# A change to a kernel

A Trainium2 kernel in raw Bass. Each change is traced through the code before it is run; then its result is given, and at the end why.

## The inputs

From the reference program:

~~~python
kernel_name = 'mk_adaln_d1_jaxref_r8_1dbc68'
~~~

The reference program's inputs, by name, type and shape:

~~~text
L0_attn_x: float32 [8, 256, 128]
L0_attn_W_qkv: float32 [384, 128]
L0_attn_W_o: float32 [128, 128]
L0_ffn_gate_weight: float32 [8, 128]
L0_ffn_e_score_correction_bias: float32 [8]
L0_ffn_gate_proj: float32 [8, 64, 128]
L0_ffn_up_proj: float32 [8, 64, 128]
L0_ffn_down_proj: float32 [8, 128, 64]
L0_c: float32 [8, 128]
L0_wmod: float32 [128, 768]
~~~

## The kernel

This version passes the check below. Parts that the changes do not touch are left out, as marked.

~~~python
from contextlib import ExitStack
import numpy as np
import concourse.bass as bass
from concourse import mybir
ALU = mybir.AluOpType
ACT = mybir.ActivationFunctionType
AX = mybir.AxisListType
F32 = mybir.dt.float32
F32R = mybir.dt.float32r
BF16 = mybir.dt.bfloat16
B, S, D = 8, 256, 128
H, DH = 16, 8
KB = 32
NKB = S // KB
G = D // KB
NHG = H // G
PAIR = 2
NPAIR = NHG // PAIR
QT = 2
QBT = NKB // QT
CELLS = 3 * QBT
LIVE = CELLS - 1
PARTS = QT * NPAIR
NSRC = 128 // KB
VW = G * DH + G
VB = 2
BY_ROW = [[1, NKB], [NKB, KB]]
OP = 64
XBUF = 4
E, I = 8, 64
NT = S // 128
EI = E * I
NC_ = EI // 128
NG, GSZ = 4, 2
TOPK = TOPKG = 2
EPS = 1e-5
GATE_MIN = 0.25
MASKED = -1e30
BANK = 512
COMPARE_STEPS = 4 + 2 + 1 + 1
ROUTE = COMPARE_STEPS + 1 + 4
GPAD, EPAD = NG - 1, E - 1
MODS = 6
SA, CA, GA, SB, CB, GB = range(MODS)
C_ID = 0
C_MASK = C_ID + 128
C_NI = C_MASK + 2 * KB
C_ONES = C_NI + KB
C_REP = C_ONES + 128
C_DEN = C_REP + 128
C_HEAD = C_DEN + G
C_END = C_HEAD + G
# ... lines 53 to 66 left out
def live(t):
    return 1 if t == 0 else 0
def key_blocks(t):
    for kb in range(max(0, t * QBT - 1), min(NKB, (t + 1) * QBT + 1)):
        lo, hi = max(t * QBT, kb - 1), min((t + 1) * QBT - 1, kb + 1)
        yield kb, lo, hi
def cell(t, kb, q):
    return QBT * (kb - q + 1) + q - t * QBT
def view(ap, dims):
    return bass.AP(ap.tensor, ap.offset, [list(ap.ap[0])] + [list(d) for d in dims])
def program(nc, x, wqkv, wo, gate_w, bias, w_gu, w_down, c_t, wmod, consts, v_spill, out):
    with ExitStack() as ctx:
        def sb(name, shape, dt=F32):
            return ctx.enter_context(nc.sbuf_tensor(name, shape, dt))
        def sem(name):
            return ctx.enter_context(nc.semaphore(name))
        con = sb("con", [128, C_END])
        wqkv_sb, wo_sb = sb("wqkv_sb", [128, 3, D]), sb("wo_sb", [128, D])
# ... lines 85 to 91 left out
        mod = sb("mod", [128, MODS, B])
# ... lines 93 to 96 left out
        mask_bf = sb("mask_bf", [128, 2, KB], BF16)
        quad_ones = sb("quad_ones", [128, 128], F32R)
        minus_half = sb("minus_half", [128, NT])
        x_sb = sb("x_sb", [128, XBUF, NT, D])
        stats1, mv1 = sb("stats1", [128, NT, 6]), sb("mv1", [128, NT, 2])
        veps1, rstd1, negm1, shift1 = (sb(n, [128, NT]) for n in ("veps1", "rstd1", "negm1", "shift1"))
        xn1 = sb("xn1", [128, NT, D])
        h_t = sb("h_t", [128, S])
        q_sb = sb("q_sb", [128, S])
        k_bd = sb("k_bd", [128, NKB, G, KB])
        v_sb = sb("v_sb", [128, G, NT, NHG * DH])
# ... lines 108 to 136 left out
        ps = ctx.enter_context(nc.psum_tensor("ps", [128, 8, BANK], F32))
        OB, W0, W1, W2 = 4, 5, 6, 7
        c_loaded, mod1_loaded, mod_loaded, consts_loaded, qkv_loaded, w_loaded = (
            sem("c_loaded"), sem("mod1_loaded"), sem("mod_loaded"), sem("consts_loaded"), sem("qkv_loaded"),
            sem("w_loaded"))
        mod1_ready = sem("mod1_ready")
        zeroed, silu_step, mod_step, consts_made = sem("zeroed"), sem("silu_step"), sem("mod_step"), sem("consts_made")
        w_parts = sem("w_parts")
        dens_made, pads_made, earlier_beats = sem("dens_made"), sem("pads_made"), sem("earlier_beats")
        tanh_c_ready, mod_ps, gate_ps, gate_row_ready = (
            sem("tanh_c_ready"), sem("mod_ps"), sem("gate_ps"), sem("gate_row_ready"))
        x_loaded = [sem(f"x_loaded{k}") for k in range(XBUF)]
        out_stored, last_ready, last_actw_ready = sem("out_stored"), sem("last_ready"), sem("last_actw_ready")
        xt_ps, k_ps, qv_ps = sem("xt_ps"), sem("k_ps"), sem("qv_ps")
        scores_ps, shifted_ps, pv_ps = sem("scores_ps"), sem("shifted_ps"), sem("pv_ps")
        ot_ps, ont_ps, wo_ps = sem("ot_ps"), sem("ont_ps"), sem("wo_ps")
        h2t_ps, logits_ps, up_ps, actt_ps, down_ps = (
            sem("h2t_ps"), sem("logits_ps"), sem("up_ps"), sem("actt_ps"), sem("down_ps"))
        ln1_stat, ln1_var, xn1_ready = sem("ln1_stat"), sem("ln1_var"), sem("xn1_ready")
        blkmax_ready, rowmax_ready, shift_ready = sem("blkmax_ready"), sem("rowmax_ready"), sem("shift_ready")
        rden_ready, on_ready, x1_ready, ln2_stat, ln2_var, xn2_ready = (
            sem("rden_ready"), sem("on_ready"), sem("x1_ready"), sem("ln2_stat"), sem("ln2_var"), sem("xn2_ready"))
        route_step, cw_ready, gate_a_ready, act_ready, yg_ready = (
            sem("route_step"), sem("cw_ready"), sem("gate_a_ready"), sem("act_ready"), sem("yg_ready"))
        h_ready, q_ready, k_ready, probs_ready, o_ready, ont_ready = (
            sem("h_ready"), sem("q_ready"), sem("k_ready"), sem("probs_ready"), sem("o_ready"), sem("ont_ready"))
        v_kept, v_spilled, v_ready, h2_hi_ready = sem("v_kept"), sem("v_spilled"), sem("v_ready"), sem("h2_hi_ready")
        h2_ready, ex_ready, tanh_ready, actt_ready = (
            sem("h2_ready"), sem("ex_ready"), sem("tanh_ready"), sem("actt_ready"))
        eps1_step, rstd1_step, shift1_ready, eps2_step, rstd2_step, shift2_ready = (
            sem("eps1_step"), sem("rstd1_step"), sem("shift1_ready"), sem("eps2_step"), sem("rstd2_step"),
            sem("shift2_ready"))
        h2_lo_ready, wog_ready, actw_ready, out_ready = (
            sem("h2_lo_ready"), sem("wog_ready"), sem("actw_ready"), sem("out_ready"))
        def wait(eng, s, b, per, k):
            v = b * per + k
            if isinstance(v, int) and v <= 0:
                return
            eng.wait_ge(s, v)
        def steps(step):
            for i in range(B):
                step(i, i + 1 < B, i >= 1, i >= 2)
        ident = con[:, C_ID:C_ID + 128]
        def up_banks(b, t):
            return {(B - 2, 1): (0, 1), (B - 1, 0): (2, 3), (B - 1, 1): (0, 1)}.get((b, t), (W0, W1))
        def down_bank(b, t):
            return {B - 2: OB, B - 1: 2 + t}.get(b, W1)
        block = ctx.enter_context(nc.Block())
        @block.sync
        def _(sp):
            def load_x(b):
                wait(sp, x1_ready, b - XBUF, 1, 1)
                sp.dma_start(x_sb[:, b % XBUF], x[b].rearrange("(t p) d -> p t d", p=128)).then_inc(x_loaded[b % XBUF], 16)
            def store(b, tiles):
                src = out_sb if b < B - 1 else out_last
                sp.dma_start(out[b].rearrange("(t p) d -> p t d", p=128)[:, tiles], src[:, tiles])\
                  .then_inc(out_stored, 16)
            def place_values(b):
# ... lines 195 to 197 left out
                wait(sp, v_spilled, b, 16, 16)
                wait(sp, pv_ps, b - VB, PARTS, PARTS)
                for g in range(G):
                    sp.dma_start(v_bd[g * KB:(g + 1) * KB, b % VB, :, :, g * DH:(g + 1) * DH]
# ... lines 202 to 204 left out
            def step(i, pre, tail, ffn):
                if i + 3 < B:
                    load_x(i + 3)
                if pre:
                    place_values(i + 1)
                if ffn:
                    wait(sp, out_ready, i - 2, 1, 1)
                    store(i - 2, slice(0, NT))
            load_x(0)
            sp.dma_start(wm_sb[:, 0:2 * D], wmod[:, 0:2 * D]).then_inc(mod1_loaded, 16)
            sp.dma_start(con[:], consts).then_inc(consts_loaded, 16)
            sp.dma_start(wqkv_sb[:], wqkv).then_inc(qkv_loaded, 16)
            sp.dma_start(wm_sb[:, 2 * D:], wmod[:, 2 * D:]).then_inc(mod_loaded, 16)
            load_x(1)
            for dst, src in ((wo_sb, wo), (gw_sb, gate_w), (bias_sb, bias), (wgu_sb, w_gu), (wd_sb, w_down)):
                sp.dma_start(dst[:], src).then_inc(w_loaded, 16)
            load_x(2)
            sp.wait_ge(dens_made, 1)
            place_values(0)
            steps(step)
            sp.wait_ge(out_ready, B - 1)
            store(B - 2, slice(0, NT))
            for t in range(NT):
                sp.wait_ge(last_ready, t + 1)
                store(B - 1, slice(t, t + 1))
            sp.wait_ge(out_stored, 16 * (B - 1 + NT))
        @block.gpsimd
        def _(pool):
            def norm_scale(b, var, mv, veps, negm, step_done, rs, rs_done, used, sh, ready):
                wait(pool, var, b, NT, NT)
                nc.gpsimd.tensor_scalar(veps[:], mv[:, :, 1], EPS, None, ALU.add).then_inc(step_done, 1)
                wait(pool, ready, b, 1, 0)
# ... lines 237 to 242 left out
            def scale_x(b):
                norm_scale(b, ln1_var, mv1, veps1, negm1, eps1_step, rstd1, rstd1_step, xn1_ready, shift1, shift1_ready)
            def scale_wo(i):
                if i == 0:
                    pool.wait_ge(w_loaded, 5 * 16)
                pool.wait_ge(gate_row_ready, min(i // 2 + 1, 4))
                wait(pool, wo_ps, i, 1, 0)
                nc.gpsimd.tensor_tensor(wo_g[:], wo_sb[:], gate_row[:, i, 0, :], ALU.mult).then_inc(wog_ready, 1)
            def weigh_experts(b, t):
                wait(pool, cw_ready, b, 1, 1)
                wait(pool, act_ready, b, NT, t + 1)
                wait(pool, actt_ps, b, NT, 0)
                nc.gpsimd.tensor_tensor(
                    act_w[:, t, :].rearrange("p (e i) -> p e i", e=E),
                    act[:, t, :].rearrange("p (e i) -> p e i", e=E),
                    view(cw[:, t, :], [[1, E], [0, I]]), ALU.mult).then_inc(actw_ready, 1)
            def scale_x1(i):
                norm_scale(i, ln2_var, mv2, veps2, negm2, eps2_step, rstd2, rstd2_step, xn2_ready, shift2, shift2_ready)
            def low_part(i):
                wait(pool, h2_hi_ready, i, 1, 1)
                wait(pool, up_ps, i, NT, 0)
                nc.gpsimd.tensor_tensor(h2_lo[:], h2_t[:], h2_hi[:].bitcast(F32), ALU.subtract)\
                  .then_inc(h2_lo_ready, 1)
            def add_output(b):
                wait(pool, yg_ready, b, 1, 1)
                wait(pool, out_stored, b, 16, 0)
                nc.gpsimd.tensor_tensor(out_sb[:], y_g[:], x1[:, b % 2], ALU.add).then_inc(out_ready, 1)
            def step(i, pre, tail, ffn):
                if ffn:
                    weigh_experts(i - 2, 0)
                if tail:
                    scale_x1(i - 1)
                if ffn:
                    weigh_experts(i - 2, 1)
                if tail:
                    low_part(i - 1)
                if i + 2 < B:
                    scale_x(i + 2)
                if ffn:
                    add_output(i - 2)
                scale_wo(i)
            nc.gpsimd.memset(minus_half[:], -0.5).then_inc(zeroed, 1)
            nc.gpsimd.memset(v_bd[:], 0.0).then_inc(zeroed, 1)
            nc.gpsimd.memset(o_t[:], 0.0).then_inc(zeroed, 1)
            pool.wait_ge(zeroed, 3)
            scale_x(0)
            scale_x(1)
            steps(step)
            weigh_experts(B - 2, 0)
            scale_x1(B - 1)
            weigh_experts(B - 2, 1)
# ... lines 294 to 297 left out
        def _(act_e):
            def normalise(b, xs, rs, sh, sh_ready, xn, ready):
                wait(act_e, sh_ready, b, 1, 1)
                for t in range(NT):
                    nc.scalar.activation(xn[:, t, :], xs[:, t, :], ACT.Identity, scale=rs[:, t:t + 1],
                                         bias=sh[:, t:t + 1]).then_inc(ready, 1)
            def norm1_apply(b):
                wait(act_e, xt_ps, b, 1, 0)
                normalise(b, x_sb[:, b % XBUF], rstd1, shift1, shift1_ready, xn1, xn1_ready)
            def apply_norm2(i):
                wait(act_e, h2t_ps, i, 1, 0)
                normalise(i, x1[:, i % 2], rstd2, shift2, shift2_ready, xn2, xn2_ready)
            def modulate_x(b):
                wait(act_e, xt_ps, b, 1, 1)
                wait(act_e, qv_ps, b, 1, 0)
                nc.scalar.activation(view(h_t[:, 0:1], BY_ROW), ps[:, W0, 0:S], ACT.Identity, scale=mod[:, CA, b:b + 1],
                                     bias=mod[:, SA, b:b + 1]).then_inc(h_ready, 1)
            def keep_q(b):
                wait(act_e, qv_ps, b, 1, 1)
                wait(act_e, scores_ps, b, QT * NHG, 0)
                nc.scalar.activation(q_sb[:], view(ps[:, W0, 0:1], BY_ROW), ACT.Copy).then_inc(q_ready, 1)
            def keep_v(b):
                wait(act_e, qv_ps, b, 1, 1)
                wait(act_e, v_spilled, b, 16, 0)
                nc.scalar.activation(v_sb[:], view(ps[:, W0, S:S + 1], [[NHG * DH, G], [D, NT], [1, NHG * DH]]), ACT.Copy)\
                  .then_inc(v_kept, 1)
            def modulate_h2(i):
                wait(act_e, h2t_ps, i, 1, 1)
                wait(act_e, up_ps, i, NT, 0)
                nc.scalar.activation(h2_t[:], ps[:, W2, 0:S], ACT.Identity, scale=mod[:, CB, i:i + 1],
                                     bias=mod[:, SB, i:i + 1]).then_inc(h2_ready, 1)
            def high_part(i):
                wait(act_e, h2_ready, i, 1, 1)
                wait(act_e, up_ps, i, NT, 0)
                nc.scalar.activation(h2_hi[:], h2_t[:], ACT.Copy).then_inc(h2_hi_ready, 1)
            def route_input(i):
                wait(act_e, logits_ps, i, 1, 1)
                wait(act_e, route_step, i, ROUTE, 0)
                nc.scalar.activation(ex[:].rearrange("p t e -> p (t e)"), ps[:, W2, 0:NT * E], ACT.Exp,
                                     scale=-1.0).then_inc(ex_ready, 1)
            def keep_gates(part):
                wait(act_e, gate_ps, part, 1, 1)
                nc.scalar.activation(gate_row[:, 2 * part:2 * part + 2].rearrange("p b w d -> p (b w d)"),
                                     ps[:, W1, :], ACT.Copy).then_inc(gate_row_ready, 1)
            def split_weights():
                act_e.wait_ge(w_loaded, 5 * 16)
                nc.scalar.activation(w_hi[:].rearrange("p w e -> p (w e)"), wgu_sb[:].rearrange("p w e -> p (w e)"),
                                     ACT.Copy).then_inc(w_parts, 1)
            def keep_on(i):
                wait(act_e, ont_ps, i, 1, 1)
                nc.scalar.activation(on_t[:], ps[:, W2, 0:S], ACT.Copy).then_inc(ont_ready, 1)
            def exponentials(i, t, pair):
                part = t * NPAIR + pair + 1
                wait(act_e, shifted_ps, i, PARTS, part)
                wait(act_e, pv_ps, i - 1, PARTS, part)
                hgs, cols = slice(pair * PAIR, (pair + 1) * PAIR), slice(live(t) * KB, (live(t) + LIVE) * KB)
                nc.scalar.activation(probs[:, t, hgs, cols], ps[:, hgs, cols], ACT.Exp,
                                     scale=float(DH) ** -0.5).then_inc(probs_ready, 1)
            def keep_o(i):
                wait(act_e, pv_ps, i, PARTS, PARTS)
                wait(act_e, ot_ps, i, 1, 0)
                for p0 in (0, OP):
                    nc.scalar.activation(o_t[p0:p0 + VW].rearrange("p a q -> p (a q)"), ps[p0:p0 + VW, OB, :],
                                         ACT.Copy).then_inc(o_ready, 1)
            def tanh_gate(b, t):
                wait(act_e, up_ps, b, NT, t + 1)
                wait(act_e, gate_a_ready, b, NT, t)
                nc.scalar.activation(tanh_g[:], ps[:, up_banks(b, t)[0], :], ACT.Tanh, scale=0.5).then_inc(tanh_ready, 1)
            def keep_act_t(b, t):
                wait(act_e, actt_ps, b, NT, t + 1)
                nc.scalar.activation(act_t[:, t].rearrange("p c n -> p (c n)"), ps[:, W0 + t, :],
                                     ACT.Copy).then_inc(actt_ready, 1)
            def step(i, pre, tail, ffn):
                if tail:
                    keep_o(i - 1)
                if ffn:
                    tanh_gate(i - 2, 0)
                exponentials(i, 0, 0)
                if tail:
                    keep_on(i - 1)
                exponentials(i, 0, 1)
                if ffn:
                    tanh_gate(i - 2, 1)
                if tail:
                    apply_norm2(i - 1)
                    modulate_h2(i - 1)
                if ffn:
                    keep_act_t(i - 2, 0)
                    keep_act_t(i - 2, 1)
                if tail:
                    route_input(i - 1)
                if pre:
                    modulate_x(i + 1)
                if i < 2:
                    keep_gates(2 * i)
                if i == 0:
                    split_weights()
                if tail:
                    high_part(i - 1)
                exponentials(i, 1, 0)
                exponentials(i, 1, 1)
                if i < 2:
                    keep_gates(2 * i + 1)
                if pre:
                    keep_q(i + 1)
                    keep_v(i + 1)
                if i + 2 < B:
                    norm1_apply(i + 2)
            act_e.dma_start(ct_sb[:], c_t).then_inc(c_loaded, 16)
            nc.scalar.preload_act_table(ACT.Exp)
            act_e.wait_ge(c_loaded, 16)
            nc.scalar.activation(ct_t[:], ct_sb[:], ACT.Tanh, scale=0.5).then_inc(tanh_c_ready, 1)
            norm1_apply(0)
            act_e.wait_ge(mod1_ready, 2)
            modulate_x(0)
            act_e.wait_ge(zeroed, 3)
            keep_q(0)
            keep_v(0)
            norm1_apply(1)
            steps(step)
            keep_o(B - 1)
            tanh_gate(B - 2, 0)
            keep_on(B - 1)
# ... lines 421 to 432 left out
        def _(pe):
            def transpose_norm(b, bank, xn, ready, done):
                wait(pe, ready, b, NT, NT)
                for t in range(NT):
                    last = nc.tensor.transpose(ps[:, bank, t * 128:(t + 1) * 128], xn[:, t, :], ident)
                last.then_inc(done, 1)
            def transpose_x(b):
                wait(pe, actt_ready, b - 3, NT, 1)
                wait(pe, v_kept, b, 1, 0)
                transpose_norm(b, W0, xn1, xn1_ready, xt_ps)
            def project_qkv(b):
                wait(pe, h_ready, b, 1, 1)
                if b == 1:
                    pe.wait_ge(gate_row_ready, 2)
                wait(pe, ex_ready, b - 2, 1, 1)
                nc.tensor.matmul(ps[:, W2, 0:S], wqkv_sb[:, 1], h_t[:], start=True, stop=True).then_inc(k_ps, 1)
                nc.tensor.matmul(ps[:, W0, 0:S], wqkv_sb[:, 0], h_t[:], start=True, stop=True)
                for t in range(NT):
                    last = nc.tensor.matmul(ps[:, W0, S + t * D:S + (t + 1) * D], h_t[:, t * 128:(t + 1) * 128],
                                            wqkv_sb[:, 2], start=True, stop=True)
                last.then_inc(qv_ps, 1)
            def scores(i, t):
                if t == 0:
                    wait(pe, k_ready, i, 1, 1)
                    wait(pe, q_ready, i, 1, 1)
                wait(pe, probs_ready, i, PARTS, t * NPAIR)
# ... lines 459 to 473 left out
            def subtract_max(i, t, pair):
                wait(pe, shift_ready, i, PARTS, t * NPAIR + pair + 1)
                for hg in range(pair * PAIR, (pair + 1) * PAIR):
                    last = nc.tensor.matmul(ps[:, hg, 0:CELLS * KB], quad_ones[:],
                                            view(shift[:, hg, 0:1], [[0, 3], [1, QBT * KB]]),
                                            start=False, stop=True, skip_group_check=True)
                last.then_inc(shifted_ps, 1)
# ... lines 481 to 495 left out
            def logits(b):
                if b == 0:
                    pe.wait_ge(w_loaded, 5 * 16)
                wait(pe, h2_ready, b, 1, 1)
                for t in range(NT):
                    last = nc.tensor.matmul(ps[:, W2, t * E:(t + 1) * E], h2_t[:, t * 128:(t + 1) * 128],
                                            gw_sb[:], start=True, stop=True)
                last.then_inc(logits_ps, 1)
# ... lines 504 to 542 left out
            def down(b, t):
                wait(pe, actt_ready, b, NT, NT if b < B - 2 else t + 1)
                for c in range(NC_):
                    last = nc.tensor.matmul(ps[:, down_bank(b, t), t * D:(t + 1) * D], act_t[:, t, c, :],
                                            wd_sb[:, c, :], start=(c == 0), stop=(c == NC_ - 1))
                last.then_inc(down_ps, 1)
# ... lines 549 to 559 left out
            def transpose_on(i):
                wait(pe, on_ready, i, 1, 1)
                for t in range(NT):
                    last = nc.tensor.transpose(ps[:, W2, t * 128:(t + 1) * 128], o_n[:, t, :], ident)
                last.then_inc(ont_ps, 1)
            def output_projection(i):
                wait(pe, ont_ready, i, 1, 1)
                wait(pe, wog_ready, i, 1, 1)
                for t in range(NT):
                    last = nc.tensor.matmul(ps[:, W2, t * D:(t + 1) * D], on_t[:, t * 128:(t + 1) * 128],
                                            wo_g[:], start=True, stop=True)
                last.then_inc(wo_ps, 1)
            def transpose_x1(i):
                wait(pe, x1_ready, i, 1, 1)
                transpose_norm(i, W2, xn2, xn2_ready, h2t_ps)
            def modulation(js, bank):
                for j in js:
                    last = nc.tensor.matmul(ps[:, bank, j * B:(j + 1) * B], wm_sb[:, j * D:(j + 1) * D], silu_c[:],
                                            start=True, stop=True)
                last.then_inc(mod_ps, 1)
            def gates_part(part):
                if part == 0:
                    pe.wait_ge(mod_step, 6)
                if part > 0:
                    pe.wait_ge(gate_row_ready, part)
                for n in range(4):
                    last = nc.tensor.matmul(ps[:, W1, n * D:(n + 1) * D],
                                            view(gates[:, n % 2, 2 * part + n // 2:2 * part + n // 2 + 1], [[0, 128]]),
                                            ident, start=True, stop=True)
                last.then_inc(gate_ps, 1)
            def step(i, pre, tail, ffn):
                scores(i, 0)
                if i == 0:
                    pe.wait_ge(mod_loaded, 16)
                    modulation((GA, SB, CB, GB), W2)
                if tail:
                    weigh_values(i - 1, 1, 0)
                    weigh_values(i - 1, 1, 1)
                if ffn:
                    up(i - 2, 0)
                if tail:
                    transpose_o(i - 1)
                subtract_max(i, 0, 0)
                subtract_max(i, 0, 1)
                if tail:
                    transpose_on(i - 1)
                    output_projection(i - 1)
                if ffn:
                    up(i - 2, 1)
                scores(i, 1)
                weigh_values(i, 0, 0)
                weigh_values(i, 0, 1)
                if tail:
                    transpose_x1(i - 1)
                if ffn:
                    transpose_act(i - 2, 0)
                    transpose_act(i - 2, 1)
                if tail:
                    logits(i - 1)
                if pre:
                    transpose_x(i + 1)
                if i < 2:
                    gates_part(2 * i)
                subtract_max(i, 1, 0)
                subtract_max(i, 1, 1)
                if i < 2:
                    gates_part(2 * i + 1)
                if ffn:
                    down(i - 2, 0)
                if pre:
                    project_qkv(i + 1)
                if ffn:
                    down(i - 2, 1)
            pe.wait_ge(silu_step, 2)
            pe.wait_ge(mod1_loaded, 16)
            modulation((SA, CA), W1)
            pe.wait_ge(consts_loaded, 16)
            transpose_x(0)
            pe.wait_ge(qkv_loaded, 16)
            project_qkv(0)
            pe.wait_ge(consts_made, 4)
            pe.wait_ge(dens_made, 1)
            steps(step)
            weigh_values(B - 1, 1, 0)
            weigh_values(B - 1, 1, 1)
            up(B - 2, 0)
# ... lines 646 to 661 left out
        @block.vector
        def _(dve):
            def norm_stats(b, xs, stats, stat, mv, var, used):
                for t in range(NT):
                    nc.vector.bn_stats(stats[:, t, :], xs[:, t, :]).then_inc(stat, 1)
                wait(dve, stat, b, NT, NT)
                wait(dve, used, b, 1, 0)
                for t in range(NT):
                    nc.vector.bn_aggr(mv[:, t, :], stats[:, t, :]).then_inc(var, 1)
            def norm1(b):
                wait(dve, x_loaded[b % XBUF], b // XBUF, 16, 16)
                norm_stats(b, x_sb[:, b % XBUF], stats1, ln1_stat, mv1, ln1_var, rstd1_step)
            def keep_k(b):
                wait(dve, k_ps, b, 1, 1)
                wait(dve, scores_ps, b, QT * NHG, 0)
                nc.vector.tensor_tensor(k_bd[:], view(ps[:, W2, 0:1], [[1, NKB], [0, G], [NKB, KB]]),
                                        view(con[:, C_HEAD:C_HEAD + 1], [[0, NKB], [1, G], [0, KB]]),
                                        ALU.mult).then_inc(k_ready, 1)
            def block_max(i, t):
                wait(dve, scores_ps, i, QT * NHG, (t + 1) * NHG)
                wait(dve, rowmax_ready, i - 1, QT, t + 1)
                nc.vector.tensor_reduce(
                    blkmax[:, t, :, live(t):live(t) + LIVE],
                    view(ps[:, 0, live(t) * KB:live(t) * KB + 1], [[BANK, NHG], [KB, LIVE], [1, KB]]),
                    AX.X, ALU.max, apply_transpose=True).then_inc(blkmax_ready, 1)
# ... lines 687 to 767 left out
            def residual(i):
                wait(dve, wo_ps, i, 1, 1)
                wait(dve, out_ready, i - 2, 1, 1)
                nc.vector.tensor_tensor(x1[:, i % 2], ps[:, W2, 0:NT * D].rearrange("p (t d) -> p t d", t=NT),
                                        x_sb[:, i % XBUF], ALU.add).then_inc(x1_ready, 1)
            def norm2(i):
                wait(dve, x1_ready, i, 1, 1)
                norm_stats(i, x1[:, i % 2], stats2, ln2_stat, mv2, ln2_var, rstd2_step)
            def gate_output(b):
                wait(dve, down_ps, b, NT, NT)
                wait(dve, out_ready, b, 1, 0)
                nc.vector.tensor_tensor(
                    y_g[:], ps[:, down_bank(b, 0), 0:NT * D].rearrange("p (t d) -> p t d", t=NT),
                    view(gate_row[:, b, 1, :], [[0, NT], [1, D]]), ALU.mult).then_inc(yg_ready, 1)
            def finish_output(t):
                b = B - 1
                wait(dve, down_ps, b, NT, t + 1)
                nc.vector.tensor_tensor(y_last[:, t], ps[:, down_bank(b, t), t * D:(t + 1) * D],
                                        gate_row[:, b, 1, :], ALU.mult).then_inc(yg_ready, 1)
                dve.wait_ge(yg_ready, B + t)
                nc.vector.tensor_tensor(out_last[:, t], y_last[:, t], x1[:, b % 2, t], ALU.add)\
                  .then_inc(last_ready, 1)
            def split_low():
                dve.wait_ge(w_parts, 1)
                nc.vector.tensor_tensor(w_lo[:], wgu_sb[:], w_hi[:].bitcast(F32), ALU.subtract).then_inc(w_parts, 1)
            def finish_modulation():
                dve.wait_ge(mod_ps, 2)
                nc.vector.tensor_copy(mod[:, GA:].rearrange("p m b -> p (m b)"), ps[:, W2, GA * B:MODS * B])\
                  .then_inc(mod_step, 1)
                dve.wait_ge(mod_step, 1)
                nc.vector.tensor_scalar(mod[:, CB, :], mod[:, CB, :], 1.0, None, ALU.add).then_inc(mod_step, 1)
                nc.vector.tensor_scalar(gsign[:], mod[:, GA::3, :], 0.0, 2.0, ALU.is_ge, ALU.mult).then_inc(mod_step, 1)
                nc.vector.scalar_tensor_tensor(out=gabs[:], in0=mod[:, GA::3, :], scalar=-1.0, in1=mod[:, GA::3, :],
                                               op0=ALU.mult, op1=ALU.max).then_inc(mod_step, 1)
                dve.wait_ge(mod_step, 4)
                nc.vector.tensor_scalar(gsize[:], gabs[:], GATE_MIN, None, ALU.max).then_inc(mod_step, 1)
                dve.wait_ge(mod_step, 5)
                nc.vector.scalar_tensor_tensor(out=gates[:], in0=gsign[:], scalar=-1.0, in1=gsize[:],
                                               op0=ALU.add, op1=ALU.mult).then_inc(mod_step, 1)
            def step(i, pre, tail, ffn):
                block_max(i, 0)
                row_maximum(i, 0)
                if i == 0:
                    finish_modulation()
                if tail:
                    normalise_o(i - 1)
                if ffn:
                    activate(i - 2, 0)
                if tail:
                    residual(i - 1)
                    norm2(i - 1)
                if i + 2 < B:
                    norm1(i + 2)
                if ffn:
                    activate(i - 2, 1)
                block_max(i, 1)
                row_maximum(i, 1)
                if tail:
                    route_compare(i - 1)
                if pre:
                    keep_k(i + 1)
                if i == 0:
                    split_low()
                if ffn:
                    gate_output(i - 2)
                if tail:
                    route_weights(i - 1)
            dve.memset(blkmax[:], -3e38).then_inc(consts_made, 1)
            dve.memset(gsum[:], -3e38).then_inc(pads_made, 1)
            dve.memset(allowed[:], -3e38).then_inc(pads_made, 1)
            norm1(0)
            dve.wait_ge(tanh_c_ready, 1)
            nc.vector.scalar_tensor_tensor(out=silu2_c[:], in0=ct_t[:], scalar=1.0, in1=ct_sb[:],
                                           op0=ALU.add, op1=ALU.mult).then_inc(silu_step, 1)
            dve.wait_ge(silu_step, 1)
            nc.vector.tensor_scalar(silu_c[:], silu2_c[:], 0.5, None, ALU.mult).then_inc(silu_step, 1)
            dve.wait_ge(mod_ps, 1)
            nc.vector.tensor_copy(mod[:, SA, :], ps[:, W1, SA * B:(SA + 1) * B]).then_inc(mod1_ready, 1)
            nc.vector.tensor_scalar(mod[:, CA, :], ps[:, W1, CA * B:(CA + 1) * B], 1.0, None, ALU.add)\
              .then_inc(mod1_ready, 1)
            dve.wait_ge(consts_loaded, 16)
            nc.vector.tensor_copy(rep_bf[:], con[:, C_REP:C_REP + 128]).then_inc(consts_made, 1)
            nc.vector.tensor_copy(mask_bf[:].rearrange("p a q -> p (a q)"),
                                  con[:, C_MASK:C_MASK + 2 * KB]).then_inc(consts_made, 1)
            nc.vector.tensor_copy(quad_ones[:], con[:, C_ONES:C_ONES + 128]).then_inc(consts_made, 1)
            dve.wait_ge(zeroed, 3)
            nc.vector.tensor_copy(view(v_bd[:, 0, 0, 0, G * DH:G * DH + 1], [[VW, VB * NKB * NHG], [1, G]]),
                                  view(con[:, C_DEN:C_DEN + 1], [[0, VB * NKB * NHG], [1, G]])).then_inc(dens_made, 1)
            keep_k(0)
            norm1(1)
            steps(step)
            normalise_o(B - 1)
            activate(B - 2, 0)
# ... lines 861 to 878 left out
    up = lambda w: t(w.reshape(EI, D).T)
# ... lines 880 to 891 left out
def kernel(**inputs):
# ... lines 893 to 896 left out
    aps = {k: nc.dram_tensor(k, v.shape, F32, kind="ExternalInput").ap() for k, v in arrays.items()}
    out = nc.dram_tensor("out", (B, S, D), F32, kind="ExternalOutput").ap()
    v_spill = nc.dram_tensor("v_spill", (VB, G, S, NHG * DH), F32, kind="Internal").ap()
# ... lines 900 to 902 left out
~~~

## The check

Each version is built for the chip and then run in the instruction-level simulator with its race detector on. The run must end, and the outputs must be finite and agree with the reference within bounds. A version can fail by a data race, a semaphore race, a deadlock, NaN or inf, wrong values, a read of memory that it has not written, or a refusal by the build. The simulator fills memory that was never written with NaN and refuses most reads of bytes that still belong to an earlier tile. The race detector takes semaphore waits and drains, with what follows from them, as order. Queue order serves between TensorE's matmuls and transposes, except in the row-tile case below; on another engine it does not order a compute instruction's write after an earlier compute instruction's read, whatever the distance. It also counts as data races, when nothing orders them, two engines on one PSUM bank and 32-partition quadrant, reads included; two matmuls from different row tiles of one tiling mode into one bank and quadrant; and two Pool instructions in which different Q7 cores both read or both write the same 16 partitions, the cores being counted from each operand's start partition. A wait on an engine's compute instruction covers its earlier compute instructions. Most reads of SBUF or PSUM bytes last written under another tensor's name are refused, padding included.

## Change 1, to the kernel above

~~~diff
--- before.py
+++ after.py
@@ -97,6 +97,7 @@
         mask_bf = sb("mask_bf", [128, 2, KB], BF16)
         quad_ones = sb("quad_ones", [128, 128], F32R)
         minus_half = sb("minus_half", [128, NT])
+        idle_bf = sb("idle_bf", [128, BANK], BF16)
         x_sb = sb("x_sb", [128, XBUF, NT, D])
         stats1, mv1 = sb("stats1", [128, NT, 6]), sb("mv1", [128, NT, 2])
         veps1, rstd1, negm1, shift1 = (sb(n, [128, NT]) for n in ("veps1", "rstd1", "negm1", "shift1"))
@@ -143,11 +144,13 @@
         zeroed, silu_step, mod_step, consts_made = sem("zeroed"), sem("silu_step"), sem("mod_step"), sem("consts_made")
         w_parts = sem("w_parts")
         dens_made, pads_made, earlier_beats = sem("dens_made"), sem("pads_made"), sem("earlier_beats")
+        idle_made = sem("idle_made")
         tanh_c_ready, mod_ps, gate_ps, gate_row_ready = (
             sem("tanh_c_ready"), sem("mod_ps"), sem("gate_ps"), sem("gate_row_ready"))
         x_loaded = [sem(f"x_loaded{k}") for k in range(XBUF)]
         out_stored, last_ready, last_actw_ready = sem("out_stored"), sem("last_ready"), sem("last_actw_ready")
         xt_ps, k_ps, qv_ps = sem("xt_ps"), sem("k_ps"), sem("qv_ps")
+        q_ps = sem("q_ps")
         scores_ps, shifted_ps, pv_ps = sem("scores_ps"), sem("shifted_ps"), sem("pv_ps")
         ot_ps, ont_ps, wo_ps = sem("ot_ps"), sem("ont_ps"), sem("wo_ps")
         h2t_ps, logits_ps, up_ps, actt_ps, down_ps = (
@@ -174,11 +177,13 @@
                 return
             eng.wait_ge(s, v)
         def steps(step):
-            for i in range(B):
-                step(i, i + 1 < B, i >= 1, i >= 2)
+            for i in range(2, B):
+                step(i, i + 1 < B, True, True)
         ident = con[:, C_ID:C_ID + 128]
         def up_banks(b, t):
             return {(B - 2, 1): (0, 1), (B - 1, 0): (2, 3), (B - 1, 1): (0, 1)}.get((b, t), (W0, W1))
+        def v_bank(b):
+            return OB if b == 0 else W0
         def down_bank(b, t):
             return {B - 2: OB, B - 1: 2 + t}.get(b, W1)
         block = ctx.enter_context(nc.Block())
@@ -207,20 +212,23 @@
                     load_x(i + 3)
                 if pre:
                     place_values(i + 1)
-                if ffn:
-                    wait(sp, out_ready, i - 2, 1, 1)
-                    store(i - 2, slice(0, NT))
+                wait(sp, out_ready, i - 2, 1, 1)
+                store(i - 2, slice(0, NT))
             load_x(0)
             sp.dma_start(wm_sb[:, 0:2 * D], wmod[:, 0:2 * D]).then_inc(mod1_loaded, 16)
             sp.dma_start(con[:], consts).then_inc(consts_loaded, 16)
             sp.dma_start(wqkv_sb[:], wqkv).then_inc(qkv_loaded, 16)
+            load_x(1)
             sp.dma_start(wm_sb[:, 2 * D:], wmod[:, 2 * D:]).then_inc(mod_loaded, 16)
-            load_x(1)
             for dst, src in ((wo_sb, wo), (gw_sb, gate_w), (bias_sb, bias), (wgu_sb, w_gu), (wd_sb, w_down)):
                 sp.dma_start(dst[:], src).then_inc(w_loaded, 16)
             load_x(2)
+            load_x(3)
             sp.wait_ge(dens_made, 1)
             place_values(0)
+            place_values(1)
+            load_x(4)
+            place_values(2)
             steps(step)
             sp.wait_ge(out_ready, B - 1)
             store(B - 2, slice(0, NT))
@@ -267,19 +275,22 @@
                 wait(pool, yg_ready, b, 1, 1)
                 wait(pool, out_stored, b, 16, 0)
                 nc.gpsimd.tensor_tensor(out_sb[:], y_g[:], x1[:, b % 2], ALU.add).then_inc(out_ready, 1)
+            def first_step():
+                scale_x(2)
+                scale_wo(0)
+            def second_step():
+                scale_x(3)
+                scale_x1(0)
+                scale_wo(1)
+                low_part(0)
             def step(i, pre, tail, ffn):
-                if ffn:
-                    weigh_experts(i - 2, 0)
-                if tail:
-                    scale_x1(i - 1)
-                if ffn:
-                    weigh_experts(i - 2, 1)
-                if tail:
-                    low_part(i - 1)
+                weigh_experts(i - 2, 0)
+                scale_x1(i - 1)
+                weigh_experts(i - 2, 1)
+                low_part(i - 1)
                 if i + 2 < B:
                     scale_x(i + 2)
-                if ffn:
-                    add_output(i - 2)
+                add_output(i - 2)
                 scale_wo(i)
             nc.gpsimd.memset(minus_half[:], -0.5).then_inc(zeroed, 1)
             nc.gpsimd.memset(v_bd[:], 0.0).then_inc(zeroed, 1)
@@ -287,6 +298,8 @@
             pool.wait_ge(zeroed, 3)
             scale_x(0)
             scale_x(1)
+            first_step()
+            second_step()
             steps(step)
             weigh_experts(B - 2, 0)
             scale_x1(B - 1)
@@ -313,13 +326,13 @@
                 nc.scalar.activation(view(h_t[:, 0:1], BY_ROW), ps[:, W0, 0:S], ACT.Identity, scale=mod[:, CA, b:b + 1],
                                      bias=mod[:, SA, b:b + 1]).then_inc(h_ready, 1)
             def keep_q(b):
-                wait(act_e, qv_ps, b, 1, 1)
+                wait(act_e, q_ps if b in (0, 2) else qv_ps, b, 1, 1)
                 wait(act_e, scores_ps, b, QT * NHG, 0)
                 nc.scalar.activation(q_sb[:], view(ps[:, W0, 0:1], BY_ROW), ACT.Copy).then_inc(q_ready, 1)
             def keep_v(b):
                 wait(act_e, qv_ps, b, 1, 1)
                 wait(act_e, v_spilled, b, 16, 0)
-                nc.scalar.activation(v_sb[:], view(ps[:, W0, S:S + 1], [[NHG * DH, G], [D, NT], [1, NHG * DH]]), ACT.Copy)\
+                nc.scalar.activation(v_sb[:], view(ps[:, v_bank(b), S:S + 1], [[NHG * DH, G], [D, NT], [1, NHG * DH]]), ACT.Copy)\
                   .then_inc(v_kept, 1)
             def modulate_h2(i):
                 wait(act_e, h2t_ps, i, 1, 1)
@@ -367,37 +380,52 @@
                 wait(act_e, actt_ps, b, NT, t + 1)
                 nc.scalar.activation(act_t[:, t].rearrange("p c n -> p (c n)"), ps[:, W0 + t, :],
                                      ACT.Copy).then_inc(actt_ready, 1)
+            def first_step():
+                modulate_x(1)
+                exponentials(0, 0, 0)
+                exponentials(0, 0, 1)
+                keep_gates(0)
+                split_weights()
+                keep_q(1)
+                keep_v(1)
+                norm1_apply(2)
+                exponentials(0, 1, 0)
+                exponentials(0, 1, 1)
+            def second_step():
+                modulate_x(2)
+                keep_gates(1)
+                keep_o(0)
+                keep_gates(2)
+                exponentials(1, 0, 0)
+                keep_on(0)
+                exponentials(1, 0, 1)
+                apply_norm2(0)
+                keep_q(2)
+                modulate_h2(0)
+                high_part(0)
+                route_input(0)
+                exponentials(1, 1, 0)
+                exponentials(1, 1, 1)
+                keep_v(2)
+                keep_gates(3)
+                norm1_apply(3)
             def step(i, pre, tail, ffn):
-                if tail:
-                    keep_o(i - 1)
-                if ffn:
-                    tanh_gate(i - 2, 0)
+                keep_o(i - 1)
+                tanh_gate(i - 2, 0)
                 exponentials(i, 0, 0)
-                if tail:
-                    keep_on(i - 1)
+                keep_on(i - 1)
                 exponentials(i, 0, 1)
-                if ffn:
-                    tanh_gate(i - 2, 1)
-                if tail:
-                    apply_norm2(i - 1)
-                    modulate_h2(i - 1)
-                if ffn:
-                    keep_act_t(i - 2, 0)
-                    keep_act_t(i - 2, 1)
-                if tail:
-                    route_input(i - 1)
+                tanh_gate(i - 2, 1)
+                apply_norm2(i - 1)
+                modulate_h2(i - 1)
+                keep_act_t(i - 2, 0)
+                keep_act_t(i - 2, 1)
+                route_input(i - 1)
                 if pre:
                     modulate_x(i + 1)
-                if i < 2:
-                    keep_gates(2 * i)
-                if i == 0:
-                    split_weights()
-                if tail:
-                    high_part(i - 1)
+                high_part(i - 1)
                 exponentials(i, 1, 0)
                 exponentials(i, 1, 1)
-                if i < 2:
-                    keep_gates(2 * i + 1)
                 if pre:
                     keep_q(i + 1)
                     keep_v(i + 1)
@@ -407,13 +435,14 @@
             nc.scalar.preload_act_table(ACT.Exp)
             act_e.wait_ge(c_loaded, 16)
             nc.scalar.activation(ct_t[:], ct_sb[:], ACT.Tanh, scale=0.5).then_inc(tanh_c_ready, 1)
-            norm1_apply(0)
             act_e.wait_ge(mod1_ready, 2)
             modulate_x(0)
             act_e.wait_ge(zeroed, 3)
             keep_q(0)
             keep_v(0)
             norm1_apply(1)
+            first_step()
+            second_step()
             steps(step)
             keep_o(B - 1)
             tanh_gate(B - 2, 0)
@@ -440,17 +469,25 @@
                 wait(pe, actt_ready, b - 3, NT, 1)
                 wait(pe, v_kept, b, 1, 0)
                 transpose_norm(b, W0, xn1, xn1_ready, xt_ps)
-            def project_qkv(b):
+            def project_k(b):
                 wait(pe, h_ready, b, 1, 1)
-                if b == 1:
-                    pe.wait_ge(gate_row_ready, 2)
-                wait(pe, ex_ready, b - 2, 1, 1)
+                if b == 2:
+                    pe.wait_ge(x1_ready, 1)
+                else:
+                    wait(pe, ex_ready, b - 2, 1, 1)
                 nc.tensor.matmul(ps[:, W2, 0:S], wqkv_sb[:, 1], h_t[:], start=True, stop=True).then_inc(k_ps, 1)
-                nc.tensor.matmul(ps[:, W0, 0:S], wqkv_sb[:, 0], h_t[:], start=True, stop=True)
+            def project_q(b):
+                wait(pe, h_ready, b, 1, 1)
+                nc.tensor.matmul(ps[:, W0, 0:S], wqkv_sb[:, 0], h_t[:], start=True, stop=True).then_inc(q_ps, 1)
+            def project_v(b):
                 for t in range(NT):
-                    last = nc.tensor.matmul(ps[:, W0, S + t * D:S + (t + 1) * D], h_t[:, t * 128:(t + 1) * 128],
+                    last = nc.tensor.matmul(ps[:, v_bank(b), S + t * D:S + (t + 1) * D], h_t[:, t * 128:(t + 1) * 128],
                                             wqkv_sb[:, 2], start=True, stop=True)
                 last.then_inc(qv_ps, 1)
+            def project_qkv(b):
+                project_k(b)
+                project_q(b)
+                project_v(b)
             def scores(i, t):
                 if t == 0:
                     wait(pe, k_ready, i, 1, 1)
@@ -571,6 +608,8 @@
                 last.then_inc(wo_ps, 1)
             def transpose_x1(i):
                 wait(pe, x1_ready, i, 1, 1)
+                if i == 0:
+                    pe.wait_ge(k_ready, 3)
                 transpose_norm(i, W2, xn2, xn2_ready, h2t_ps)
             def modulation(js, bank):
                 for j in js:
@@ -587,58 +626,93 @@
                                             view(gates[:, n % 2, 2 * part + n // 2:2 * part + n // 2 + 1], [[0, 128]]),
                                             ident, start=True, stop=True)
                 last.then_inc(gate_ps, 1)
+            def keep_clock(count, bank):
+                for _ in range(count):
+                    nc.tensor.matmul(ps[:, bank, :], idle_bf[:, 0:128], idle_bf[:], start=True, stop=True)
+            def first_step():
+                scores(0, 0)
+                transpose_x(1)
+                pe.wait_ge(mod_loaded, 16)
+                modulation((GA, SB, CB, GB), W1)
+                project_qkv(1)
+                pe.wait_ge(v_kept, 1)
+                keep_clock(3, OB)
+                subtract_max(0, 0, 0)
+                subtract_max(0, 0, 1)
+                gates_part(0)
+                keep_clock(2, OB)
+                scores(0, 1)
+                gates_part(1)
+                weigh_values(0, 0, 0)
+                weigh_values(0, 0, 1)
+                transpose_x(2)
+                subtract_max(0, 1, 0)
+                subtract_max(0, 1, 1)
+            def second_step():
+                weigh_values(0, 1, 0)
+                scores(1, 0)
+                weigh_values(0, 1, 1)
+                gates_part(2)
+                pe.wait_ge(gate_row_ready, 3)
+                keep_clock(2, W1)
+                transpose_o(0)
+                subtract_max(1, 0, 0)
+                transpose_on(0)
+                subtract_max(1, 0, 1)
+                project_q(2)
+                output_projection(0)
+                scores(1, 1)
+                project_k(2)
+                weigh_values(1, 0, 0)
+                weigh_values(1, 0, 1)
+                transpose_x1(0)
+                project_v(2)
+                logits(0)
+                subtract_max(1, 1, 0)
+                subtract_max(1, 1, 1)
+                gates_part(3)
             def step(i, pre, tail, ffn):
                 scores(i, 0)
-                if i == 0:
-                    pe.wait_ge(mod_loaded, 16)
-                    modulation((GA, SB, CB, GB), W2)
-                if tail:
-                    weigh_values(i - 1, 1, 0)
-                    weigh_values(i - 1, 1, 1)
-                if ffn:
-                    up(i - 2, 0)
-                if tail:
-                    transpose_o(i - 1)
+                weigh_values(i - 1, 1, 0)
+                weigh_values(i - 1, 1, 1)
+                up(i - 2, 0)
+                transpose_o(i - 1)
                 subtract_max(i, 0, 0)
                 subtract_max(i, 0, 1)
-                if tail:
-                    transpose_on(i - 1)
-                    output_projection(i - 1)
-                if ffn:
-                    up(i - 2, 1)
+                transpose_on(i - 1)
+                output_projection(i - 1)
+                up(i - 2, 1)
                 scores(i, 1)
                 weigh_values(i, 0, 0)
                 weigh_values(i, 0, 1)
-                if tail:
-                    transpose_x1(i - 1)
-                if ffn:
-                    transpose_act(i - 2, 0)
-                    transpose_act(i - 2, 1)
-                if tail:
-                    logits(i - 1)
+                transpose_x1(i - 1)
+                transpose_act(i - 2, 0)
+                transpose_act(i - 2, 1)
+                logits(i - 1)
                 if pre:
                     transpose_x(i + 1)
-                if i < 2:
-                    gates_part(2 * i)
                 subtract_max(i, 1, 0)
                 subtract_max(i, 1, 1)
-                if i < 2:
-                    gates_part(2 * i + 1)
-                if ffn:
-                    down(i - 2, 0)
+                down(i - 2, 0)
                 if pre:
                     project_qkv(i + 1)
-                if ffn:
-                    down(i - 2, 1)
+                down(i - 2, 1)
+            pe.wait_ge(idle_made, 1)
+            keep_clock(8, 0)
             pe.wait_ge(silu_step, 2)
             pe.wait_ge(mod1_loaded, 16)
             modulation((SA, CA), W1)
+            keep_clock(1, 0)
             pe.wait_ge(consts_loaded, 16)
             transpose_x(0)
+            keep_clock(2, 0)
             pe.wait_ge(qkv_loaded, 16)
             project_qkv(0)
+            keep_clock(2, 0)
             pe.wait_ge(consts_made, 4)
             pe.wait_ge(dens_made, 1)
+            first_step()
+            second_step()
             steps(step)
             weigh_values(B - 1, 1, 0)
             weigh_values(B - 1, 1, 1)
@@ -662,12 +736,18 @@
         @block.vector
         def _(dve):
             def norm_stats(b, xs, stats, stat, mv, var, used):
+                wait(dve, var, b, NT, 0)
                 for t in range(NT):
                     nc.vector.bn_stats(stats[:, t, :], xs[:, t, :]).then_inc(stat, 1)
                 wait(dve, stat, b, NT, NT)
                 wait(dve, used, b, 1, 0)
                 for t in range(NT):
                     nc.vector.bn_aggr(mv[:, t, :], stats[:, t, :]).then_inc(var, 1)
+            def norm1_apply_first():
+                dve.wait_ge(rstd1_step, 1)
+                for t in range(NT):
+                    nc.vector.tensor_scalar(xn1[:, t, :], x_sb[:, 0, t, :], mv1[:, t, 0:1], rstd1[:, t:t + 1],
+                                            ALU.subtract, ALU.mult).then_inc(xn1_ready, 1)
             def norm1(b):
                 wait(dve, x_loaded[b % XBUF], b // XBUF, 16, 16)
                 norm_stats(b, x_sb[:, b % XBUF], stats1, ln1_stat, mv1, ln1_var, rstd1_step)
@@ -792,7 +872,7 @@
                 nc.vector.tensor_tensor(w_lo[:], wgu_sb[:], w_hi[:].bitcast(F32), ALU.subtract).then_inc(w_parts, 1)
             def finish_modulation():
                 dve.wait_ge(mod_ps, 2)
-                nc.vector.tensor_copy(mod[:, GA:].rearrange("p m b -> p (m b)"), ps[:, W2, GA * B:MODS * B])\
+                nc.vector.tensor_copy(mod[:, GA:].rearrange("p m b -> p (m b)"), ps[:, W1, GA * B:MODS * B])\
                   .then_inc(mod_step, 1)
                 dve.wait_ge(mod_step, 1)
                 nc.vector.tensor_scalar(mod[:, CB, :], mod[:, CB, :], 1.0, None, ALU.add).then_inc(mod_step, 1)
@@ -804,34 +884,45 @@
                 dve.wait_ge(mod_step, 5)
                 nc.vector.scalar_tensor_tensor(out=gates[:], in0=gsign[:], scalar=-1.0, in1=gsize[:],
                                                op0=ALU.add, op1=ALU.mult).then_inc(mod_step, 1)
+            def first_step():
+                norm1(2)
+                block_max(0, 0)
+                row_maximum(0, 0)
+                finish_modulation()
+                block_max(0, 1)
+                row_maximum(0, 1)
+                keep_k(1)
+                norm1(3)
+            def second_step():
+                block_max(1, 0)
+                row_maximum(1, 0)
+                normalise_o(0)
+                split_low()
+                residual(0)
+                norm2(0)
+                keep_k(2)
+                block_max(1, 1)
+                row_maximum(1, 1)
+                route_compare(0)
+                route_weights(0)
             def step(i, pre, tail, ffn):
                 block_max(i, 0)
                 row_maximum(i, 0)
-                if i == 0:
-                    finish_modulation()
-                if tail:
-                    normalise_o(i - 1)
-                if ffn:
-                    activate(i - 2, 0)
-                if tail:
-                    residual(i - 1)
-                    norm2(i - 1)
+                normalise_o(i - 1)
+                activate(i - 2, 0)
+                residual(i - 1)
+                norm2(i - 1)
                 if i + 2 < B:
                     norm1(i + 2)
-                if ffn:
-                    activate(i - 2, 1)
+                activate(i - 2, 1)
                 block_max(i, 1)
                 row_maximum(i, 1)
-                if tail:
-                    route_compare(i - 1)
+                route_compare(i - 1)
                 if pre:
                     keep_k(i + 1)
-                if i == 0:
-                    split_low()
-                if ffn:
-                    gate_output(i - 2)
-                if tail:
-                    route_weights(i - 1)
+                gate_output(i - 2)
+                route_weights(i - 1)
+            dve.memset(idle_bf[:], 0.5).then_inc(idle_made, 1)
             dve.memset(blkmax[:], -3e38).then_inc(consts_made, 1)
             dve.memset(gsum[:], -3e38).then_inc(pads_made, 1)
             dve.memset(allowed[:], -3e38).then_inc(pads_made, 1)
@@ -845,16 +936,19 @@
             nc.vector.tensor_copy(mod[:, SA, :], ps[:, W1, SA * B:(SA + 1) * B]).then_inc(mod1_ready, 1)
             nc.vector.tensor_scalar(mod[:, CA, :], ps[:, W1, CA * B:(CA + 1) * B], 1.0, None, ALU.add)\
               .then_inc(mod1_ready, 1)
+            norm1_apply_first()
             dve.wait_ge(consts_loaded, 16)
             nc.vector.tensor_copy(rep_bf[:], con[:, C_REP:C_REP + 128]).then_inc(consts_made, 1)
             nc.vector.tensor_copy(mask_bf[:].rearrange("p a q -> p (a q)"),
                                   con[:, C_MASK:C_MASK + 2 * KB]).then_inc(consts_made, 1)
             nc.vector.tensor_copy(quad_ones[:], con[:, C_ONES:C_ONES + 128]).then_inc(consts_made, 1)
+            norm1(1)
             dve.wait_ge(zeroed, 3)
             nc.vector.tensor_copy(view(v_bd[:, 0, 0, 0, G * DH:G * DH + 1], [[VW, VB * NKB * NHG], [1, G]]),
                                   view(con[:, C_DEN:C_DEN + 1], [[0, VB * NKB * NHG], [1, G]])).then_inc(dens_made, 1)
             keep_k(0)
-            norm1(1)
+            first_step()
+            second_step()
             steps(step)
             normalise_o(B - 1)
             activate(B - 2, 0)
~~~

### Trace

1. The diff, hunk by hunk.
   - SBUF gains `idle_bf` [128, 512] BF16. New semaphores are `idle_made` and `q_ps`.
   - `steps` now runs i = 2..B-1. `v_bank(b)` gives OB (bank 4) for b = 0, else W0 (bank 5).
   - SP: load order changes, and `place_values(0..2)` and `load_x(3)`, `load_x(4)` are unrolled.
   - Pool: `first_step` and `second_step` are unrolled.
   - ACT: `keep_q` waits on `q_ps` for b in (0, 2). `keep_v` reads `v_bank(b)`. The first two steps are unrolled, and `norm1_apply(0)` is removed.
   - PE: `project_qkv` is split into k (W2), q (W0) and v (`v_bank`). `transpose_x1(0)` waits `k_ready` 3. `keep_clock` writes banks 0, OB and W1. `modulation` of the gates moves to W1.
   - DVE: `norm_stats` gains a `var` wait. `norm1_apply_first` writes `xn1`. `finish_modulation` reads W1. `first_step` and `second_step` are unrolled, and the idle memset is added.

2. `idle_bf`: `dve.memset(idle_bf[:], 0.5).then_inc(idle_made, 1)` comes before `pe.wait_ge(idle_made, 1)`. Operands are bf16 [128,128] and [128,512], and the output is 512 fp32 columns, one bank. Bank 0 has no other reader until scores(0,0), which PE issues later. Legal and written first. `scores` start flags are left out. The cells are 11 live of 12 at t = 0 (1..11) and at t = 1 (0..10), matching LIVE, so the value 32 that the idle matmuls leave in cell 0 is not read at t = 0.

3. `norm1_apply_first`: does it read finished data? `dve.wait_ge(rstd1_step, 1)` follows the Pool scale, which waited `ln1_var` 2, so mv1 has landed; x_sb was waited in `norm1(0)`. `norm_scale` is partly left out; `used` in `norm_stats` needs one `rstd1_step` per b, consistent with the wait. Both pointer scalars are fp32, one dtype, as the Trainium skill on VectorE requires. The next mv1 write, bn_aggr(1), follows a wait on `ln1_stat` 4. Those bn_stats queue after the apply, and such a wait covers earlier DVE instructions. Closed.

4. `xn1_ready` now gets 2 increments from DVE and later ones from ACT. Can they mix? ACT `norm1_apply(1)` waits `xt_ps` 1, and that transpose waited `xn1_ready` 2. The increments are ordered.

5. V of batch 0 in OB: `project_v(0)` writes bank 4 columns 256..511 while `keep_q(0)` reads bank 5 after `q_ps` 1. Different banks. `keep_v(0)` reads bank 4, and PE's `pe.wait_ge(v_kept, 1)` precedes `keep_clock(3, OB)`. `transpose_x(1)` into W0 waits `v_kept` 1, and keep_v(0) queues after keep_q(0) on ACT. Closed.

6. W1: the DVE reads of SA and CA precede `mod1_ready` 2, then modulate_x(0), h_ready 1 and project_k(0) on PE, so the gate modulation is behind them. `gates_part(0)` waits `mod_step` 6, part 1 waits `gate_row_ready` 1, part 2 waits 2, and `pe.wait_ge(gate_row_ready, 3)` precedes `keep_clock(2, W1)`. Closed by these counts.

7. W2: project_k(1) has no ex wait (b-2 = -1). keep_k(0) read W2; scores(0,0) waits `k_ready` 1 first. project_k(2) waits `x1_ready` 1, after residual(0) has read W2. transpose_x1(0) waits `k_ready` 3, after keep_k(2). Ordered. transpose_o and weigh_values are left out in part.

8. Deadlock through the first steps.
   - modulate_x(1) needs xt_ps 2 and qv_ps 1, both issued before project_k(1) waits h_ready 2.
   - keep_q(1) needs qv_ps 2 and scores_ps 8; scores(0,1) needs only probs_ready 2, given by exponentials(0,0,*).
   - transpose_x(2) needs v_kept 2 and xn1_ready 6, both from ACT's first_step before exponentials(0,1,*).
   - Pool scale_x(3) needs ln1_var 8 from DVE norm1(3), which needs rstd1_step 3 from scale_x(2).
   - keep_gates(2) needs gates_part(2), which needs gate_row_ready 2 from keep_gates(1), earlier on ACT. keep_o(0) between them needs pv_ps 4, issued earlier on PE.
   - keep_k(2) needs k_ps 3 and scores_ps 16. scores(1,1) precedes project_k(2) and needs probs_ready 6 from exponentials(1,0,1).
   - load_x(4) needs x1_ready 1, and residual(0) needs nothing from place_values(2).
   
   No cycle in the printed lines.

9. W0 in batch 2. `project_q(2)` waits h_ready 3, writes bank 5 columns 0..255 and raises q_ps to 3. `keep_q(2)` waits q_ps 3 and scores_ps 16, then reads bank 5 columns 0..255. PE later runs `project_v(2)`, with v_bank(2) = W0: bank 5 columns 256..511, all four quadrants. What puts keep_q(2) before project_v(2)?

10. PE between project_q(2) and project_v(2):
    - output_projection(0) waits ont_ready 1 and wog_ready 1;
    - scores(1,1) waits probs_ready 4 + 2 = 6;
    - project_k(2) waits h_ready 3 and x1_ready 1;
    - weigh_values(1,0,*) have partly hidden waits;
    - transpose_x1(0) waits x1_ready 1, k_ready 3 and xn2_ready 2.
    
    `project_v` itself contains no wait.

11. ACT's second_step order is `exponentials(1, 0, 1)`, `apply_norm2(0)`, `keep_q(2)`, `modulate_h2(0)`. ont_ready, probs_ready 6 and xn2_ready 2 all come from instructions before keep_q(2), so none covers it. k_ready 3 comes from DVE keep_k(2), which waits k_ps 3 and scores_ps 16, not q_ready. wog_ready comes from Pool, whose printed waits name w_loaded, gate_row_ready and wo_ps.

12. Could a hidden weigh_values wait close it? ACT increments after keep_q(2) start with modulate_h2(0), which needs h2t_ps 1 from transpose_x1(0), issued after weigh_values(1,0,*). Only q_ready 3 itself could serve there, and weighing V has no use for the next batch's q. The printed waiter on q_ready is scores(i, 0), which for batch 2 comes after project_v(2).

13. Timing also brings them close. Once apply_norm2(0) ends, ACT starts keep_q(2), while PE, if already past its other waits, needs only two 128-column transposes into W2 before project_v(2). The Trainium skill on PSUM states that a TensorE write and a ScalarE read in one bank × quadrant collide even at disjoint columns. The check counts that as a data race.

14. Remaining batches: for b = 1 and b ≥ 3, keep_q waits qv_ps, raised after the V matmuls, so PE is finished with the bank. transpose_x(3) waits v_kept 3, behind keep_v(2). Only b = 2 is exposed; b = 0 is saved by OB.

15. Weighing: no deadlock, unwritten read or illegal operand was found. The one fault is ACT's keep_q(2) read of bank 5 against PE's project_v(2) write, unordered on every schedule as printed. The forecast is a PSUM bank conflict reported as a data race in second_step.

Verdict before the run: it fails with a data race (chance of passing: 7 in 100).

### Result

The version failed with a data race.

~~~text
PsumBankConflict: PSUM bank conflict (core 0): PE WRITE(ps) and the earlier Activation READ(ps) both use PSUM bank 5, partitions 0-31, and nothing orders them: the earlier instruction is Activation instruction #29 and engine PE is only synchronized with Activation instructions through #28.
Prior Instruction I-492 : ACT Activation wait:S[scores_ps]>=16 out=[dt.float32@q_sb_set:[[256, 128], [1, 256]]] in=[dt.float32@ps_set+2560:[[4096, 128], [1, 8], [8, 32]], 0, 1, 0] func=ActivationFunctionType.Copy  update:S[q_ready]++1
Current Instruction I-1148 :  PE Matmult out=[dt.float32@ps_set+2816:[[4096, 128], [1, 128]]] in=[dt.float32@wqkv_sb_set+256:[[384, 128], [1, 128]], dt.float32@h_t_set:[[256, 128], [1, 128]]] start_tensor_calc=True stop_tensor_calc=True tile_size=(128, 128) tile_position=(0, 0) 
~~~

## Trying a fix

Steps 9 to 12 already found this fault. I-492 is `keep_q(2)`, waiting `scores_ps` 16 and reading from offset 2560, bank 5; I-1148 is a `project_v(2)` matmul writing at 2816, columns 256 on. PE knows Activation only through #28, not #29. PE needs `q_ready` 3 first. `keep_gates(3)` likely leaves W1 equally open before `up(0, 0)`.

~~~diff
--- before.py
+++ after.py
@@ -667,4 +667,5 @@
                 weigh_values(1, 0, 1)
                 transpose_x1(0)
+                pe.wait_ge(q_ready, 3)
                 project_v(2)
                 logits(0)
@@ -672,4 +673,5 @@
                 subtract_max(1, 1, 1)
                 gates_part(3)
+                pe.wait_ge(gate_row_ready, 4)
             def step(i, pre, tail, ffn):
                 scores(i, 0)
~~~

`q_ready` 3 comes only after the bank 5 read. Its producer needs `q_ps` 3, `scores_ps` 16 and `apply_norm2(0)`, none of which needs `project_v(2)`, so no cycle arises. `gate_row_ready` 4 needs `gates_part(3)`, already issued, and also puts `keep_v(2)` and `keep_gates(3)` before `up(0, 0)`. The main risk is a second conflict in the reordered first steps that this one hid, resting on left-out waits. Chance of passing: 82 in 100.

The patched version passed the check.

The run confirms that the two waits together remove the conflict without a deadlock; the patched version was not run on a chip. By the code, the `q_ready` 3 wait cures the fault and gives up the overlap of `keep_q(2)` with `project_v(2)`. The claim that `keep_gates(3)` likely leaves W1 open guesses at the left-out body of `up`. No run had the `q_ready` 3 wait without the `gate_row_ready` 4 wait, so the second may be surplus.

## Why change 1 failed

The rule is in the check, and the Trainium skill's page on PSUM agrees: two engines that use one bank and quadrant with nothing to keep their accesses apart can conflict, even at disjoint columns. Before the change `keep_q` waited `qv_ps` for every batch, raised by the last V matmul, so no V write was left to meet its read.

On a chip an overlap can end in `PSUM_COLLISION`, status 1004, with wrong data for the reader, as that page measured. This kernel on a chip: not run.

The trace in hindsight. The forecast was right. Steps 9 to 11 decided it: the missing wait in `project_v` and the ACT order `apply_norm2(0)`, `keep_q(2)`. Step 12 rested on the left-out body of `weigh_values`; the message settles that doubt, since it gives the last ACT instruction that PE was synchronized with. Step 13's closeness in time is a guess that no run measured. Steps 2 and 7 leaned partly on hidden lines. Step 6 called W1 closed without asking what puts `keep_gates(3)` before `up(0, 0)`, which the printed lines leave open. The no-deadlock reading of step 8 is borne out in the simulator by the patched version, which keeps the order of those first steps and adds two PE waits.

To carry over. When one completion signal for matmuls sharing a PSUM bank and quadrant is split so that a reader may start after the first part, check that each later matmul into that bank and quadrant is ordered after the reader, by its own wait or an earlier one, or comes before the signal the reader awaits; disjoint columns do not separate them.
